# A change to a kernel

A Trainium2 kernel in raw Bass. Each change is traced through the code before it is run; then its result is given, and at the end why.

## The inputs

From the reference program:

~~~python
kernel_name = 'mk_cond_seq_d2_seqx_r4_6b415d'
~~~

The reference program's inputs, by name, type and shape:

~~~text
x: float32 [32, 64, 256]
cond_256: float32 [32, 64]
L0_cond_norm_w: float32 [256, 64]
L0_cond_up_w: float32 [2048, 256]
L0_cond_down_w: float32 [256, 1024]
L1_cond_Wd: float32 [128, 256]
L1_cond_bd: float32 [128]
L1_cond_Wu: float32 [256, 128]
L1_cond_bu: float32 [256]
L1_cond_Wdd: float32 [32768, 64]
L1_cond_bdd: float32 [32768]
L1_cond_Wdu: float32 [32768, 64]
L1_cond_bdu: float32 [32768]
~~~

## The kernel

This version passes the check below.

~~~python
import concourse.bass as bass
from concourse import mybir
from contextlib import ExitStack
def build_program(nc, x, cond, norm_w, up_w, down_w, Wd, bd, Wu, bu, Wdd, bdd, Wdu, bdu, out):
    fp32, fp32r, bf16, i32 = mybir.dt.float32, mybir.dt.float32r, mybir.dt.bfloat16, mybir.dt.int32
    ALU, ACT, AX = mybir.AluOpType, mybir.ActivationFunctionType, mybir.AxisListType
    P = 128
    B, L, D = x.shape
    H = cond.shape[1]
    F = down_w.shape[1]
    N = Wd.shape[0]
    T = B * L // P
    BT = P // L
    KD = D // P
    KF = F // P
    FC = 512
    CH = F // FC
    G = P // 32
    HH = H // 32
    ND = N // T
    NU = D // T
    EPS, DELTA_SCALE, QMAX = 1e-6, 0.1, 127.0
    ROUND = 1.5 * 2.0 ** 23
    assert (P, B, L, D, H, F, N) == (128, 32, 64, 256, 64, 1024, 128)
    x_rows = x.rearrange("(t a) l d -> (a l) t d", a=BT)
    out_rows = out.rearrange("(t a) l d -> (a l) t d", a=BT)
    wdd_v = Wdd.rearrange("(c q p r) h -> c p q (r h)", q=ND // G, p=P, r=D // 32)
    wdu_v = Wdu.rearrange("(c q p r) h -> c p q (r h)", q=NU // G, p=P, r=N // 32)
    ctx = ExitStack()
    with ctx:
        def sb(name, shape, dt=fp32):
            return ctx.enter_context(nc.sbuf_tensor(name, shape, dt))
        def pb(name, shape, dt=fp32):
            return ctx.enter_context(nc.psum_tensor(name, shape, dt))
        def sem(name):
            return ctx.enter_context(nc.semaphore(name))
        ident = sb("ident", [P, P])
        ident16 = sb("ident16", [P, P], bf16)
        ones = sb("ones", [P, P])
        x_sb = sb("x_sb", [P, T * D])
        x1b = x_sb
        x1T = sb("x1T", [P, T * KD * P])
        upT_hi = sb("upT_hi", [P, KD, 2 * F], fp32r)
        upT_lo = sb("upT_lo", [P, KD, 2 * F], fp32r)
        wqT = sb("wqT", [P, KF, D], bf16)
        WdT = sb("WdT", [P, KD, B, N])
        WuT = sb("WuT", [P, B, D])
        base_d = sb("base_d", [P, KD, N])
        base_u = sb("base_u", [P, D])
        nat_d = sb("nat_d", [P, 2, ND * D * H // P])
        nat_u = sb("nat_u", [P, 2, NU * N * H // P])
        tr_d = sb("tr_d", [P, HH, ND // G, D])
        tr_u = sb("tr_u", [P, HH, NU // G, N])
        cdiag = sb("cdiag", [P, HH, G, B])
        cond4 = sb("cond4", [P, H])
        cond4T = sb("cond4T", [P, HH, B])
        cT = sb("cT", [H, B])
        normT = sb("normT", [H, D])
        norm_sb = sb("norm_sb", [P, KD, H])
        scaleT = sb("scaleT", [P, KD, B])
        bd_sb = sb("bd_sb", [P, 1])
        bu_sb = sb("bu_sb", [P, D])
        sumsq = sb("sumsq", [P, T])
        var = sb("var", [P, T])
        nhvar = sb("nhvar", [P, T])
        rms = sb("rms", [P, T])
        newton = sb("newton", [P, T])
        first_gelu = sb("first_gelu", [P, 1])
        wabs = sb("wabs", [P, 1])
        wmean = sb("wmean", [P, 1])
        wscale = sb("wscale", [P, 1])
        xr = [sb(f"xr{u}", [P, D]) for u in range(2)]
        hT32 = sb("hT32", [P, KD, P])
        hT_hi = [sb(f"hT_hi{u}", [P, KD, P], fp32r) for u in range(2)]
        hT_lo = [sb(f"hT_lo{u}", [P, KD, P], fp32r) for u in range(2)]
        gel = sb("gel", [P, CH, FC])
        hid = sb("hid", [P, F])
        hidr = sb("hidr", [P, F])
        q16 = [sb(f"q16_{u}", [P, F], bf16) for u in range(2)]
        qT = [sb(f"qT{u}", [P, KF, P], bf16) for u in range(2)]
        amax = sb("amax", [P, 1])
        step = [sb(f"step{u}", [P, 1]) for u in range(2)]
        istep = sb("istep", [P, 1])
        ystep = [sb(f"ystep{u}", [P, 1]) for u in range(2)]
        x1 = [sb(f"x1_{u}", [P, D]) for u in range(2)]
        dnc = [sb(f"dnc{u}", [P, N]) for u in range(2)]
        dn = [sb(f"dn{u}", [P, P]) for u in range(2)]
        down_nat = sb("down_nat", [P, KD, F])
        down16 = sb("down16", [P, KD, F], bf16)
        junk = sb("junk", [P, D], bf16)
        wd_nat = hidr[:, 0:D]
        bdd_nat = hidr[:, D:2 * D]
        wu_nat = hidr[:, 2 * D:3 * D].rearrange("p (k n) -> p k n", n=N)
        bdu_nat = hidr[:, 3 * D:4 * D].rearrange("p (k n) -> p k n", n=N)
        up_nat = x1T[:, :].rearrange("p (k d) -> p k d", d=D)
        val_ps = [pb(f"val_ps{c}", [P, FC]) for c in range(CH)]
        gate_ps = [pb(f"gate_ps{c}", [P, FC]) for c in range(CH)]
        w_ps = pb("w_ps", [P, 512])
        y_ps = pb("y_ps", [P, 512])
        t_ps = pb("t_ps", [P, 512])
        gen_ps = pb("gen_ps", [P, 512])
        scale_ps = y_ps[:, 384:384 + KD * B].rearrange("p (k b) -> p k b", b=B)
        wqT_ps = [ps[:, :].bitcast(bf16).rearrange("p (k m) -> p k m", m=P) for ps in (y_ps, w_ps)]
        base_ps = y_ps
        up_T_ps = [val_ps[1], gate_ps[1], val_ps[0], gen_ps,
                   val_ps[1], gate_ps[1], w_ps, t_ps]
        dn_ps = [val_ps[0], gate_ps[0]]
        up_ps = [val_ps[1], gate_ps[1]]
        dnT_ps = gen_ps
        s_cond_in = sem("s_cond_in")
        s_norm_in = sem("s_norm_in")
        s_bias_in = sem("s_bias_in")
        s_base_in = sem("s_base_in")
        s_x_in = [sem(f"s_x_in{g}") for g in range(3)]
        s_up_in = [sem(f"s_up_in{k}") for k in range(2)]
        s_down_in = sem("s_down_in")
        s_wdd_in = [sem(f"s_wdd_in{u}") for u in range(2)]
        s_wdu_in = [sem(f"s_wdu_in{u}") for u in range(2)]
        s_ident = sem("s_ident")
        s_pool = sem("s_pool")
        s_dve = sem("s_dve")
        s_cn_T = sem("s_cn_T")
        s_cn_sb = sem("s_cn_sb")
        s_scale_ps = sem("s_scale_ps")
        s_scale = sem("s_scale")
        s_sumsq = sem("s_sumsq")
        s_var = sem("s_var")
        s_guess = sem("s_guess")
        s_newton = sem("s_newton")
        s_rms = sem("s_rms")
        s_upT_ps = sem("s_upT_ps")
        s_upT_hi = sem("s_upT_hi")
        s_upT_lo = sem("s_upT_lo")
        s_wabs = sem("s_wabs")
        s_wsum = sem("s_wsum")
        s_wscale = sem("s_wscale")
        s_wsteps = sem("s_wsteps")
        s_ternary = sem("s_ternary")
        s_down16 = sem("s_down16")
        s_wqT_ps = sem("s_wqT_ps")
        s_wqT = sem("s_wqT")
        s_base = sem("s_base")
        s_baseT_ps = sem("s_baseT_ps")
        s_baseT = sem("s_baseT")
        s_cdiag = sem("s_cdiag")
        s_xr = sem("s_xr")
        s_xT_ps = sem("s_xT_ps")
        s_hT32 = sem("s_hT32")
        s_hT_hi = sem("s_hT_hi")
        s_hT_lo = sem("s_hT_lo")
        s_u = sem("s_u")
        s_gel = sem("s_gel")
        s_hid = sem("s_hid")
        s_amax = sem("s_amax")
        s_step = sem("s_step")
        s_istep = sem("s_istep")
        s_ystep = sem("s_ystep")
        s_hidr = sem("s_hidr")
        s_q = sem("s_q")
        s_qT = [sem(f"s_qT{u}") for u in range(2)]
        s_y = sem("s_y")
        s_x1 = sem("s_x1")
        s_x1b = sem("s_x1b")
        s_x1T_ps = sem("s_x1T_ps")
        s_x1T = sem("s_x1T")
        s_tr_d = sem("s_tr_d")
        s_tr_u = sem("s_tr_u")
        s_gd_ps = sem("s_gd_ps")
        s_gu_ps = sem("s_gu_ps")
        s_gd = sem("s_gd")
        s_gu = sem("s_gu")
        s_dn_ps = sem("s_dn_ps")
        s_dnc = sem("s_dnc")
        s_dnT_ps = sem("s_dnT_ps")
        s_dn = sem("s_dn")
        s_up_ps = sem("s_up_ps")
        s_fin = sem("s_fin")
        s_out = sem("s_out")
        NEWTON = 3
        UPG = 4
        UPN = 2 * F // P * KD // UPG
        XG = [0, 2, 4, T]
        LAG = 5
        block = ctx.enter_context(nc.Block())
        def early(t, n):
            return isinstance(t, int) and t < n
        def over_tiles(engine, tile):
            for t in range(2):
                tile(t, t)
            with engine.Fori(2, T - 3, 2) as i:
                for u in range(2):
                    tile(i + u, u)
            for t in range(T - 2, T):
                tile(t, t % 2)
        def has_chunk(c):
            return not (isinstance(c, int) and c >= T)
        def has_next(t):
            return not (isinstance(t, int) and t + 1 == T)
        def up_block(k):
            return ((1 - k // 2 % 2) * 2 + k // 4) * UPG, k % KD
        @block.sync
        def _(sp):
            def load_d(c, u):
                if not early(c, 2):
                    sp.wait_ge(s_tr_d, c - 1)
                sp.dma_start(nat_d[:, u, :].rearrange("p (q m) -> p q m", q=ND // G),
                             wdd_v[c]).then_inc(s_wdd_in[u], 16)
            def load_u(c, u):
                if not early(c, 2):
                    sp.wait_ge(s_tr_u, c - 1)
                sp.dma_start(nat_u[:, u, :].rearrange("p (q m) -> p q m", q=NU // G),
                             wdu_v[c]).then_inc(s_wdu_in[u], 16)
            x_v = x_sb[:, :].rearrange("p (t d) -> p t d", d=D)
            up_v = up_w.rearrange("(g c j p) d -> c p g j d", p=P, c=CH, j=UPG)
            up_nat_v = up_nat.rearrange("p (g c j) d -> p c g j d", c=CH, j=UPG)
            def load_x(g):
                sp.dma_start(x_v[:, XG[g]:XG[g + 1], :], x_rows[:, XG[g]:XG[g + 1], :]).then_inc(s_x_in[g], 16)
            load_x(0)
            sp.dma_start(norm_sb[:, :, :], norm_w.rearrange("(k p) h -> p k h", p=P)).then_inc(s_norm_in, 16)
            for g in range(2):
                sp.dma_start(up_nat_v[:, 0, g], up_v[0][:, g]).then_inc(s_up_in[0], 16)
            load_d(0, 0)
            load_u(0, 0)
            for g in range(2):
                sp.dma_start(up_nat_v[:, 1, g], up_v[1][:, g]).then_inc(s_up_in[1], 16)
            sp.dma_start(wd_nat[:, :], Wd).then_inc(s_base_in, 16)
            sp.dma_start(bdd_nat[:, :], bdd.rearrange("(n d) -> n d", d=D)).then_inc(s_base_in, 16)
            sp.dma_start(wu_nat[:, :, :], Wu.rearrange("(k p) n -> p k n", p=P)).then_inc(s_base_in, 16)
            sp.dma_start(bdu_nat[:, :, :], bdu.rearrange("(k p n) -> p k n", p=P, n=N)).then_inc(s_base_in, 16)
            load_x(1)
            load_d(1, 1)
            sp.dma_start(down_nat[:, :, :], down_w.rearrange("(k p) f -> p k f", p=P)).then_inc(s_down_in, 16)
            load_u(1, 1)
            load_x(2)
            sp.dma_start(bd_sb[:, :], bd[:, None]).then_inc(s_bias_in, 16)
            sp.dma_start(bu_sb[:, :], bu[None, :].to_broadcast((P, D))).then_inc(s_bias_in, 16)
            def transpose_q(t, u):
                sp.wait_ge(s_down_in, 16)
                sp.wait_ge(s_q, t + 1)
                sp.dma_start_transpose(qT[u][:, :, :], q16[u][:, :]).then_inc(s_qT[u], 16)
            def tile(t, u):
                if not early(t, 1):
                    transpose_q(t - 1, 1 - u)
                if has_chunk(t + 2):
                    load_d(t + 2, u)
                    load_u(t + 2, u)
            over_tiles(sp, tile)
            transpose_q(T - 1, 1)
            for t in range(T):
                sp.wait_ge(s_fin, t + 1)
                sp.dma_start(out_rows[:, t, :], x1b[:, t * D:t * D + D]).then_inc(s_out, 16)
            sp.wait_ge(s_out, 16 * T)
        @block.gpsimd
        def _(pool):
            nc.gpsimd.memset(ones[:, :], 1.0).then_inc(s_pool, 1)
            nc.gpsimd.memset(cdiag[:, :, :, :], 0.0).then_inc(s_cdiag, 1)
            pool.wait_ge(s_pool, 1)
            nc.gpsimd.affine_select(out=ident[:, :], in_=ones[:, :], compare_op=ALU.is_equal, fill=0.0,
                                    base=0, pattern=[[-1, P]], channel_multiplier=1).then_inc(s_ident, 1)
            pool.wait_ge(s_ident, 1)
            nc.gpsimd.tensor_copy(ident16[:, :], ident[:, :]).then_inc(s_ident, 1)
            def normalise(t, u):
                pool.wait_ge(s_rms, sum(not early(t, g) for g in XG[:-1]))
                if not early(t, 2):
                    pool.wait_ge(s_xT_ps, t - 1)
                nc.gpsimd.tensor_tensor(xr[u][:, :], x_sb[:, bass.ds(t * D, D)],
                                        rms[:, bass.ds(t, 1)].to_broadcast((P, D)), ALU.mult).then_inc(s_xr, 1)
            def add_bu(t, u):
                pool.wait_ge(s_bias_in, 16 * 2)
                pool.wait_ge(s_x1, t + 1)
                nc.gpsimd.tensor_tensor(x1b[:, bass.ds(t * D, D)], x1[u][:, :], bu_sb[:, :],
                                        ALU.add).then_inc(s_x1b, 1)
            def tile(t, u):
                if not (isinstance(t, int) and t + 2 >= T):
                    normalise(t + 2, u)
                if not early(t, 2):
                    add_bu(t - 2, u)
                if early(t, 1):
                    pool.wait_ge(s_wscale, 1)
                    nc.gpsimd.tensor_scalar(down_nat[:, :, :], down_nat[:, :, :], wscale[:, :], ROUND,
                                            ALU.mult, ALU.add).then_inc(s_wsteps, 1)
                elif early(t, 2):
                    refine_rms(2)
            def refine_rms(group):
                cut = slice(XG[group], XG[group + 1])
                v, y, z = nhvar[:, cut], rms[:, cut], newton[:, cut]
                pool.wait_ge(s_guess, group + 1)
                base = (group - 1) * (4 * NEWTON - 1)
                for n in range(NEWTON):
                    nc.gpsimd.tensor_tensor(z, y, y, ALU.mult).then_inc(s_newton, 1)
                    pool.wait_ge(s_newton, base + 4 * n + 1)
                    nc.gpsimd.tensor_tensor(z, z, v, ALU.mult).then_inc(s_newton, 1)
                    pool.wait_ge(s_newton, base + 4 * n + 2)
                    nc.gpsimd.tensor_scalar(z, z, 1.5, None, ALU.add).then_inc(s_newton, 1)
                    pool.wait_ge(s_newton, base + 4 * n + 3)
                    nc.gpsimd.tensor_tensor(y, y, z, ALU.mult).then_inc(s_rms if n == NEWTON - 1 else s_newton, 1)
                    if n < NEWTON - 1:
                        pool.wait_ge(s_newton, base + 4 * n + 4)
            for t in range(2):
                normalise(t, t)
            refine_rms(1)
            over_tiles(pool, tile)
            for t in range(T - 2, T):
                add_bu(t, t % 2)
        @block.scalar
        def _(act):
            act.dma_start(cond4[:, :], cond[None, :, :].to_broadcast((G, B, H))).then_inc(s_cond_in, 16)
            act.wait_ge(s_pool, 1)
            nc.scalar.activation(first_gelu[:, :], ones[:, 0:1], ACT.Gelu)
            def square_sums(first, last):
                act.wait_ge(s_x_in[sum(first >= g for g in XG[1:])], 16)
                for t in range(first, last):
                    if t:
                        act.wait_ge(s_sumsq, t)
                    nc.scalar.activation(junk[:, :], x_sb[:, t * D:t * D + D], ACT.Square,
                                         accum_out=sumsq[:, t:t + 1]).then_inc(s_sumsq, 1)
            def variance(group):
                cut = slice(XG[group], XG[group + 1])
                act.wait_ge(s_sumsq, XG[group + 1])
                nc.scalar.activation(var[:, cut], sumsq[:, cut], ACT.Copy, scale=1.0 / D, bias=EPS)
                nc.scalar.activation(nhvar[:, cut], sumsq[:, cut], ACT.Copy, scale=-0.5 / D,
                                     bias=-0.5 * EPS).then_inc(s_var, 1)
            def hT_high(t, u):
                act.wait_ge(s_hT32, t + 1)
                if not early(t, 2):
                    act.wait_ge(s_u, CH * (t - 1))
                nc.scalar.activation(hT_hi[u][:, :, :], hT32[:, :, :], ACT.Copy).then_inc(s_hT_hi, 1)
            def gelu(t, c):
                act.wait_ge(s_u, CH * t + c + 1)
                if not early(t, 1):
                    act.wait_ge(s_hid, CH * (t - 1) + c + 1)
                nc.scalar.activation(gel[:, c, :], gate_ps[c][:, :], ACT.Gelu).then_inc(s_gel, 1)
            def copy_x1T(t):
                act.wait_ge(s_x1T_ps, t + 1)
                nc.scalar.activation(x1T[:, bass.ds(t * KD * P, KD * P)], y_ps[:, 0:KD * P],
                                     ACT.Copy).then_inc(s_x1T, 1)
            def quantise(t):
                act.wait_ge(s_istep, t + 1)
                if not early(t, 1):
                    act.wait_ge(s_q, t)
                nc.scalar.activation(hidr[:, :], hid[:, :], ACT.Copy, scale=istep[:, :],
                                     bias=ROUND).then_inc(s_hidr, 1)
            def high_part(k):
                act.wait_ge(s_upT_ps, k + 1)
                blk, kd = up_block(k)
                nc.scalar.activation(upT_hi[:, kd, blk * P:(blk + UPG) * P], up_T_ps[k][:, :],
                                     ACT.Copy).then_inc(s_upT_hi, 1)
            def tile(t, u):
                if early(t, 1):
                    for k in range(UPN // 2, UPN):
                        high_part(k)
                gelu(t, 0)
                if early(t, 2) and not early(t, 1):
                    act.wait_ge(s_ternary, 1)
                    nc.scalar.activation(down16[:, :, :], down_nat[:, :, :], ACT.Copy,
                                         bias=-ROUND).then_inc(s_down16, 1)
                if early(t, 1):
                    act.wait_ge(s_baseT_ps, 1)
                    nc.scalar.activation(base_d[:, :, :].rearrange("p k n -> p (k n)"), base_ps[:, 0:KD * N], ACT.Copy)
                    nc.scalar.activation(base_u[:, :], base_ps[:, KD * N:KD * N + D], ACT.Copy).then_inc(s_baseT, 1)
                    square_sums(XG[1], XG[2])
                    variance(1)
                if not early(t, 2):
                    copy_x1T(t - 2)
                if has_next(t):
                    hT_high(t + 1, 1 - u)
                if early(t, 1):
                    act.wait_ge(s_down_in, 16)
                    nc.scalar.activation(down16[:, :, :], down_nat[:, :, :], ACT.Abs,
                                         accum_out=wabs[:, :]).then_inc(s_wabs, 1)
                if early(t, 2) and not early(t, 1):
                    for k in range(KD):
                        act.wait_ge(s_wqT_ps, k + 1)
                        nc.scalar.activation(wqT[:, :, k * P:(k + 1) * P], wqT_ps[k],
                                             ACT.Copy).then_inc(s_wqT, 1)
                gelu(t, 1)
                if early(t, 2) and not early(t, 1):
                    square_sums(XG[2] + 4, XG[2] + 8)
                if has_next(t):
                    quantise(t)
                if early(t, 1):
                    square_sums(XG[2], XG[2] + 4)
                elif early(t, 2):
                    square_sums(XG[2] + 8, T)
                    variance(2)
            square_sums(0, XG[1])
            variance(0)
            act.wait_ge(s_scale_ps, 1)
            nc.scalar.activation(scaleT[:, :, :], scale_ps, ACT.Copy, bias=1.0).then_inc(s_scale, 1)
            for k in range(UPN // 2):
                high_part(k)
                if k == 0:
                    hT_high(0, 0)
            over_tiles(act, tile)
            def copy_dn(t, u):
                act.wait_ge(s_dn_ps, t + 1)
                if not early(t, 2):
                    act.wait_ge(s_dnT_ps, t - 1)
                nc.scalar.activation(dnc[u][:, :], dn_ps[u][:, 0:N], ACT.Copy).then_inc(s_dnc, 1)
            def relu(t, u):
                act.wait_ge(s_dnT_ps, t + 1)
                if not early(t, 2):
                    act.wait_ge(s_up_ps, t - 1)
                nc.scalar.activation(dn[u][:, :], dnT_ps[:, 0:P], ACT.Relu, bias=bd_sb[:, :]).then_inc(s_dn, 1)
            act.wait_ge(s_bias_in, 16 * 2)
            head = LAG + 3
            for t in range(head):
                copy_dn(t, t % 2)
                if t:
                    relu(t - 1, 1 - t % 2)
                if t == 1:
                    quantise(T - 1)
                if t == 2:
                    copy_x1T(T - 2)
                if t == LAG + 2:
                    copy_x1T(T - 1)
            with act.Fori(head, T - 1, 2) as i:
                for u in range(2):
                    copy_dn(i + u, u)
                    relu(i + u - 1, 1 - u)
            relu(T - 1, 1)
        @block.vector
        def _(dve):
            chain = [0]
            def link(ins):
                chain[0] += 1
                ins.then_inc(s_dve, 1)
                dve.wait_ge(s_dve, chain[0])
            def guess_rms(group):
                dve.wait_ge(s_var, group + 1)
                cut = slice(XG[group], XG[group + 1])
                nc.vector.tensor_scalar(rms[:, cut].bitcast(i32), var[:, cut].bitcast(i32), -0.5, float(0x5f3759df),
                                        ALU.mult, ALU.add).then_inc(s_guess, 1)
            def refine_rms():
                cut = slice(0, XG[1])
                v, y, z = nhvar[:, cut], rms[:, cut], newton[:, cut]
                dve.wait_ge(s_guess, 1)
                for n in range(NEWTON):
                    link(nc.vector.tensor_tensor(z, y, y, ALU.mult))
                    link(nc.vector.tensor_tensor(z, z, v, ALU.mult))
                    last_step = nc.vector.scalar_tensor_tensor(y, z, 1.5, y, ALU.add, ALU.mult)
                    if n < NEWTON - 1:
                        link(last_step)
                last_step.then_inc(s_rms, 1)
            def hT_scale(t):
                dve.wait_ge(s_xT_ps, t + 1)
                if not early(t, 1):
                    dve.wait_ge(s_hT_hi, t)
                    dve.wait_ge(s_hT_lo, t)
                nc.vector.tensor_tensor(
                    hT32[:, :, :].rearrange("p k (a l) -> p k a l", a=BT),
                    t_ps[:, 0:KD * P].rearrange("p (k a l) -> p k a l", k=KD, a=BT),
                    scaleT[:, :, bass.ds(t * BT, BT)].unsqueeze(3).to_broadcast((P, KD, BT, L)),
                    ALU.mult).then_inc(s_hT32, 1)
            def hT_low(t, u):
                dve.wait_ge(s_hT_hi, t + 1)
                if not early(t, 2):
                    dve.wait_ge(s_u, CH * (t - 1))
                nc.vector.tensor_tensor(hT_lo[u][:, :, :], hT32[:, :, :], hT_hi[u][:, :, :].bitcast(fp32),
                                        ALU.subtract).then_inc(s_hT_lo, 1)
            def transpose_d(c, u, loads):
                dve.wait_ge(s_wdd_in[u], 16 * loads)
                if not early(c, 1):
                    dve.wait_ge(s_gd_ps, c)
                for k in range(HH):
                    src = nat_d[:, u, :].rearrange("p (q r k h) -> p k q r h", k=HH, h=32, q=ND // G)
                    dst = tr_d[:, k, :, :].rearrange("p q (l r) -> p q r l", l=32)
                    last = nc.vector.transpose(dst, src[:, k])
                last.then_inc(s_tr_d, 1)
            def transpose_u(c, u, loads):
                dve.wait_ge(s_wdu_in[u], 16 * loads)
                if not early(c, 1):
                    dve.wait_ge(s_gu_ps, c)
                for k in range(HH):
                    src = nat_u[:, u, :].rearrange("p (q r k h) -> p k q r h", k=HH, h=32, q=NU // G)
                    dst = tr_u[:, k, :, :].rearrange("p q (l r) -> p q r l", l=32)
                    last = nc.vector.transpose(dst, src[:, k])
                last.then_inc(s_tr_u, 1)
            def weights_d(c):
                dve.wait_ge(s_gd_ps, c + 1)
                nc.vector.tensor_tensor(
                    WdT[:, :, :, bass.ds(c * ND, ND)].rearrange("p k b n -> p k n b"),
                    gen_ps[:, :].rearrange("p (k n b) -> p k n b", k=KD, b=B),
                    base_d[:, :, bass.ds(c * ND, ND)].unsqueeze(3).to_broadcast((P, KD, ND, B)),
                    ALU.add).then_inc(s_gd, 1)
            def weights_u(c):
                dve.wait_ge(s_gu_ps, c + 1)
                nc.vector.tensor_tensor(
                    WuT[:, :, bass.ds(c * NU, NU)].rearrange("p b d -> p d b"),
                    gen_ps[:, :].rearrange("p (d b) -> p d b", b=B),
                    base_u[:, bass.ds(c * NU, NU)].unsqueeze(2).to_broadcast((P, NU, B)),
                    ALU.add).then_inc(s_gu, 1)
            def hidden(t, c):
                dve.wait_ge(s_gel, CH * t + c + 1)
                if c == 0 and not early(t, 1):
                    dve.wait_ge(s_hidr, t)
                nc.vector.tensor_tensor(hid[:, c * FC:c * FC + FC], val_ps[c][:, :], gel[:, c, :],
                                        ALU.mult).then_inc(s_hid, 1)
            def residual(t, u):
                nc.vector.tensor_tensor(ystep[u][:, :], step[u][:, :], wmean[:, :], ALU.mult).then_inc(s_ystep, 1)
                dve.wait_ge(s_ystep, t + 1)
                dve.wait_ge(s_y, t + 1)
                if not early(t, 2):
                    dve.wait_ge(s_x1T_ps, t - 1)
                    dve.wait_ge(s_x1b, t - 1)
                nc.vector.scalar_tensor_tensor(x1[u][:, :], y_ps[:, 0:D], ystep[u][:, :],
                                               x_sb[:, bass.ds(t * D, D)], ALU.mult, ALU.add).then_inc(s_x1, 1)
            def low_part(k):
                dve.wait_ge(s_upT_hi, k + 1)
                blk, kd = up_block(k)
                nc.vector.tensor_tensor(upT_lo[:, kd, blk * P:(blk + UPG) * P], up_T_ps[k][:, :],
                                        upT_hi[:, kd, blk * P:(blk + UPG) * P].bitcast(fp32),
                                        ALU.subtract).then_inc(s_upT_lo, 1)
            dve.wait_ge(s_cond_in, 16)
            link(nc.vector.transpose(cond4T[:, :, :], cond4[:, :].rearrange("p (k h) -> p k h", h=32)))
            dve.wait_ge(s_cdiag, 1)
            for g in range(G):
                q = slice(32 * g, 32 * g + 32)
                nc.vector.tensor_scalar(cdiag[q, :, g, :], cond4T[q, :, :], DELTA_SCALE, None,
                                        ALU.mult).then_inc(s_cdiag, 1)
            dve.wait_ge(s_cn_T, 1)
            nc.vector.tensor_copy(cT[:, :], y_ps[0:H, 0:B])
            nc.vector.tensor_copy(normT[:, :], y_ps[0:H, P:P + D]).then_inc(s_cn_sb, 1)
            guess_rms(0)
            refine_rms()
            dve.wait_ge(s_scale, 1)
            hT_scale(0)
            low_part(0)
            hT_low(0, 0)
            low_part(1)
            low_part(2)
            low_part(3)
            transpose_d(0, 0, 1)
            transpose_u(0, 0, 1)
            dve.wait_ge(s_base_in, 16 * 4)
            nc.vector.scalar_tensor_tensor(wd_nat, bdd_nat, DELTA_SCALE, wd_nat, ALU.mult, ALU.add)
            nc.vector.scalar_tensor_tensor(wu_nat, bdu_nat, DELTA_SCALE, wu_nat, ALU.mult, ALU.add).then_inc(s_base, 1)
            for k in range(UPN // 2, UPN):
                low_part(k)
            def quantised(t, u):
                dve.wait_ge(s_hidr, t + 1)
                if not early(t, 2):
                    dve.wait_ge(s_qT[u], 16 * (t // 2))
                nc.vector.tensor_scalar(q16[u][:, :], hidr[:, :], -ROUND, QMAX, ALU.add,
                                        ALU.min).then_inc(s_q, 1)
            def tile(t, u):
                hidden(t, 0)
                if early(t, 1):
                    dve.wait_ge(s_baseT, 1)
                weights_d(t)
                if has_next(t):
                    hT_scale(t + 1)
                    hT_low(t + 1, 1 - u)
                    if early(t, 1):
                        guess_rms(1)
                    transpose_d(t + 1, 1 - u, (t + 1) // 2 + 1)
                hidden(t, 1)
                if early(t, 1):
                    dve.wait_ge(s_wsum, 1)
                    link(nc.vector.tensor_scalar(wmean[:, :], y_ps[:, 0:1], 1.0 / (D * F), 1e-5, ALU.mult, ALU.max))
                    nc.vector.reciprocal(wscale[:, :], wmean[:, :]).then_inc(s_wscale, 1)
                dve.wait_ge(s_hid, CH * (t + 1))
                nc.vector.tensor_reduce(amax[:, :], hid[:, :], AX.X, ALU.max,
                                        apply_absolute_value=True).then_inc(s_amax, 1)
                dve.wait_ge(s_amax, t + 1)
                nc.vector.tensor_scalar(step[u][:, :], amax[:, :], 1e-5, 1.0 / QMAX, ALU.max,
                                        ALU.mult).then_inc(s_step, 1)
                dve.wait_ge(s_step, t + 1)
                nc.vector.reciprocal(istep[:, :], step[u][:, :]).then_inc(s_istep, 1)
                weights_u(t)
                if has_next(t):
                    quantised(t, u)
                if early(t, 1):
                    dve.wait_ge(s_wsteps, 1)
                    nc.vector.tensor_scalar(down_nat[:, :, :], down_nat[:, :, :], ROUND - 1.0, ROUND + 1.0,
                                            ALU.max, ALU.min).then_inc(s_ternary, 1)
                if not early(t, 1):
                    residual(t - 1, 1 - u)
                if has_next(t):
                    transpose_u(t + 1, 1 - u, (t + 1) // 2 + 1)
                if early(t, 2) and not early(t, 1):
                    guess_rms(2)
            over_tiles(dve, tile)
            def finish(t, u):
                dve.wait_ge(s_up_ps, t + 1)
                dve.wait_ge(s_x1b, t + 1)
                nc.vector.tensor_tensor(x1b[:, bass.ds(t * D, D)], up_ps[u][:, 0:D], x1b[:, bass.ds(t * D, D)],
                                        ALU.add).then_inc(s_fin, 1)
            for t in range(LAG):
                if t == 1:
                    quantised(T - 1, 1)
                finish(t, t % 2)
            residual(T - 1, 1)
            finish(LAG, LAG % 2)
            with dve.Fori(LAG + 1, T - 1, 2) as i:
                for u in range(2):
                    finish(i + u, u)
        @block.tensor
        def _(pe):
            def warm_up(n):
                for _ in range(n):
                    nc.tensor.matmul(gate_ps[0][:, 0:P], ident16[:, :], ident16[:, :], start=True, stop=True)
            pe.wait_ge(s_ident, 2)
            warm_up(20)
            pe.wait_ge(s_cond_in, 16)
            pe.wait_ge(s_norm_in, 16)
            nc.tensor.transpose(y_ps[0:H, 0:B], cond4[0:B, :], ident[0:B, 0:B])
            for k in range(KD):
                last = nc.tensor.transpose(y_ps[0:H, P + k * P:2 * P + k * P], norm_sb[:, k, :], ident[:, :])
            last.then_inc(s_cn_T, 1)
            warm_up(8)
            pe.wait_ge(s_cn_sb, 1)
            for k in range(KD):
                last = nc.tensor.matmul(scale_ps[:, k, :], normT[:, k * P:k * P + P], cT[:, :],
                                        start=True, stop=True)
            last.then_inc(s_scale_ps, 1)
            warm_up(16)
            def transpose_up(k):
                blk, kd = up_block(k)
                pe.wait_ge(s_up_in[k // (UPN // 2)], 16 * 2)
                for j in range(UPG):
                    last = nc.tensor.transpose(up_T_ps[k][:, j * P:j * P + P],
                                               up_nat[:, blk + j, kd * P:kd * P + P], ident[:, :])
                last.then_inc(s_upT_ps, 1)
            def transpose_base():
                pe.wait_ge(s_base, 1)
                pe.wait_ge(s_scale, 1)
                for k in range(KD):
                    nc.tensor.transpose(base_ps[:, k * N:k * N + N], wd_nat[:, k * P:k * P + P], ident[:, :])
                for k in range(KD):
                    last = nc.tensor.transpose(base_ps[:, KD * N + k * P:KD * N + k * P + P], wu_nat[:, k, :],
                                               ident[:, :])
                last.then_inc(s_baseT_ps, 1)
            def transpose_x(t, u):
                pe.wait_ge(s_xr, t + 1)
                if early(t, 2):
                    if t:
                        pe.wait_ge(s_upT_lo, UPN)
                else:
                    pe.wait_ge(s_hT32, t)
                for k in range(KD):
                    last = nc.tensor.transpose(t_ps[:, k * P:k * P + P], xr[u][:, k * P:k * P + P], ident[:, :])
                last.then_inc(s_xT_ps, 1)
            def up(t, u, c):
                if not early(t, 1):
                    pe.wait_ge(s_hid, CH * (t - 1) + c + 1)
                if c == 0:
                    pe.wait_ge(s_hT_lo, t + 1)
                for n, (ps, col) in enumerate(((gate_ps[c], F + c * FC), (val_ps[c], c * FC))):
                    if early(t, 1):
                        pe.wait_ge(s_upT_lo, 2 * (2 * c + n + 1))
                    terms = [(a, w, k) for k in range(KD)
                             for a, w in ((hT_hi, upT_hi), (hT_hi, upT_lo), (hT_lo, upT_hi))]
                    for n, (a, w, k) in enumerate(terms):
                        last = nc.tensor.matmul(ps[:, :], a[u][:, k, :], w[:, k, col:col + FC],
                                                start=n == 0, stop=n == len(terms) - 1)
                last.then_inc(s_u, 1)
            def transpose_w(k):
                pe.wait_ge(s_down16, 1)
                pe.wait_ge(s_wscale, 1)
                for f in range(KF):
                    last = nc.tensor.transpose(wqT_ps[k][:, f, :], down16[:, k, f * P:f * P + P], ident16[:, :])
                last.then_inc(s_wqT_ps, 1)
            def down(t, u):
                pe.wait_ge(s_qT[u], 16 * (t // 2 + 1))
                if early(t, 1):
                    pe.wait_ge(s_wqT, KD)
                else:
                    pe.wait_ge(s_x1T, t)
                for k in range(KF):
                    last = nc.tensor.matmul(y_ps[:, 0:D], qT[u][:, k, :], wqT[:, k, :],
                                            start=k == 0, stop=k == KF - 1)
                last.then_inc(s_y, 1)
            def generate_d(c):
                pe.wait_ge(s_tr_d, c + 1)
                if not early(c, 1):
                    pe.wait_ge(s_gu, c)
                for kd in range(KD):
                    for q in range(ND // G):
                        at = (kd * (ND // G) + q) * P
                        for k in range(HH):
                            last = nc.tensor.matmul(gen_ps[:, at:at + P], tr_d[:, k, q, kd * P:kd * P + P],
                                                    cdiag[:, k, :, :].rearrange("p g b -> p (g b)"),
                                                    start=k == 0, stop=k == HH - 1)
                last.then_inc(s_gd_ps, 1)
            def generate_u(c):
                pe.wait_ge(s_tr_u, c + 1)
                pe.wait_ge(s_gd, c + 1)
                for q in range(NU // G):
                    for k in range(HH):
                        last = nc.tensor.matmul(gen_ps[:, q * P:q * P + P], tr_u[:, k, q, :],
                                                cdiag[:, k, :, :].rearrange("p g b -> p (g b)"),
                                                start=k == 0, stop=k == HH - 1)
                last.then_inc(s_gu_ps, 1)
            def transpose_x1(t, u):
                pe.wait_ge(s_x1, t + 1)
                for k in range(KD):
                    last = nc.tensor.transpose(y_ps[:, k * P:k * P + P], x1[u][:, k * P:k * P + P], ident[:, :])
                last.then_inc(s_x1T_ps, 1)
            for k in range(UPN // 2):
                transpose_up(k)
                if k == 0:
                    transpose_x(0, 0)
            warm_up(20)
            def tile(t, u):
                up(t, u, 0)
                if early(t, 1):
                    for k, (free, n) in enumerate(((s_upT_lo, 1), (s_upT_lo, 2), (None, 0), (s_hT32, 1))):
                        if free:
                            pe.wait_ge(free, n)
                        transpose_up(UPN // 2 + k)
                    transpose_base()
                    pe.wait_ge(s_cdiag, 1 + G)
                generate_d(t)
                if not early(t, 2):
                    transpose_x1(t - 2, u)
                if has_next(t):
                    transpose_x(t + 1, 1 - u)
                up(t, u, 1)
                if early(t, 1):
                    generate_u(0)
                    pe.wait_ge(s_baseT, 1)
                    pe.wait_ge(s_wabs, 1)
                    nc.tensor.matmul(y_ps[:, 0:1], ones[:, :], wabs[:, :], start=True, stop=True).then_inc(s_wsum, 1)
                elif early(t, 2):
                    for k in range(KD):
                        transpose_w(k)
                    generate_u(1)
                    down(0, 0)
                else:
                    generate_u(t)
                    down(t - 1, 1 - u)
            over_tiles(pe, tile)
            def l1_down(t):
                pe.wait_ge(s_x1T, t + 1)
                if t >= 2:
                    pe.wait_ge(s_dnc, t - 1)
                else:
                    pe.wait_ge(s_hid, CH * T - 1)
                for k in range(KD):
                    for a in range(BT):
                        at = (t * KD + k) * P + a * L
                        last = nc.tensor.matmul(dn_ps[t % 2][a * L:a * L + L, 0:N], x1T[:, at:at + L],
                                                WdT[:, k, t * BT + a, :], start=k == 0, stop=k == KD - 1)
                last.then_inc(s_dn_ps, 1)
            def l1_transpose(t):
                pe.wait_ge(s_dnc, t + 1)
                if t:
                    pe.wait_ge(s_dn, t)
                else:
                    pe.wait_ge(s_gu, T)
                nc.tensor.transpose(dnT_ps[:, 0:P], dnc[t % 2][:, :], ident[:, :]).then_inc(s_dnT_ps, 1)
            def l1_up(t):
                pe.wait_ge(s_dn, t + 1)
                if t >= 2:
                    pe.wait_ge(s_fin, t - 1)
                else:
                    pe.wait_ge(s_hid, CH * T)
                for a in range(BT):
                    last = nc.tensor.matmul(up_ps[t % 2][a * L:a * L + L, 0:D], dn[t % 2][:, a * L:a * L + L],
                                            WuT[:, t * BT + a, :], start=True, stop=True)
                last.then_inc(s_up_ps, 1)
            pe.wait_ge(s_gd, T)
            for t in range(T + 2):
                if t < T:
                    l1_down(t)
                if 1 <= t <= T:
                    l1_transpose(t - 1)
                if t >= 2:
                    l1_up(t - 2)
                if t == 2:
                    transpose_x1(T - 2, 0)
                if t == LAG + 1:
                    down(T - 1, 1)
                if t == LAG + 2:
                    transpose_x1(T - 1, 1)
_INS = ["x", "cond_256", "L0_cond_norm_w", "L0_cond_up_w", "L0_cond_down_w", "L1_cond_Wd", "L1_cond_bd",
        "L1_cond_Wu", "L1_cond_bu", "L1_cond_Wdd", "L1_cond_bdd", "L1_cond_Wdu", "L1_cond_bdu"]
def kernel(**inputs):
    import numpy as _np
    import concourse.bacc as _bacc
    from concourse import mybir as _mybir
    from concourse.bass_utils import run_bass_kernel_spmd as _run
    nc = _bacc.Bacc("TRN2", target_bir_lowering=False, num_devices=1)
    arrays, args = {}, []
    for name in _INS:
        a = _np.ascontiguousarray(inputs[name])
        arrays[f"in_{name}"] = a
        args.append(nc.dram_tensor(f"in_{name}", a.shape, _mybir.dt.from_np(a.dtype), kind="ExternalInput").ap())
    shape = inputs["x"].shape
    args.append(nc.dram_tensor("out_0", shape, _mybir.dt.float32, kind="ExternalOutput").ap())
    build_program(nc, *args)
    r = _run(nc, [arrays], core_ids=[0])
    return r.results[0]["out_0"]
~~~

## The check

Each version is built for the chip and then run in the instruction-level simulator with its race detector on. The run must end, and the outputs must be finite and agree with the reference within bounds. A version can fail by a data race, a semaphore race, a deadlock, NaN or inf, wrong values, a read of memory that it has not written, or a refusal by the build. The simulator fills memory that was never written with NaN and refuses most reads of bytes that still belong to an earlier tile.

## Change 1, to the kernel above

~~~diff
--- before.py
+++ after.py
@@ -69,7 +69,8 @@
         wabs = sb("wabs", [P, 1])
         wmean = sb("wmean", [P, 1])
         wscale = sb("wscale", [P, 1])
-        xr = [sb(f"xr{u}", [P, D]) for u in range(2)]
+        xs = [sb(f"xs{u}", [P, D]) for u in range(2)]
+        rms_t = [sb(f"rms_t{u}", [P, 1]) for u in range(2)]
         hT32 = sb("hT32", [P, KD, P])
         hT_hi = [sb(f"hT_hi{u}", [P, KD, P], fp32r) for u in range(2)]
         hT_lo = [sb(f"hT_lo{u}", [P, KD, P], fp32r) for u in range(2)]
@@ -143,7 +144,8 @@
         s_baseT_ps = sem("s_baseT_ps")
         s_baseT = sem("s_baseT")
         s_cdiag = sem("s_cdiag")
-        s_xr = sem("s_xr")
+        s_xs = sem("s_xs")
+        s_rms_t = sem("s_rms_t")
         s_xT_ps = sem("s_xT_ps")
         s_hT32 = sem("s_hT32")
         s_hT_hi = sem("s_hT_hi")
@@ -215,21 +217,21 @@
             up_nat_v = up_nat.rearrange("p (g c j) d -> p c g j d", c=CH, j=UPG)
             def load_x(g):
                 sp.dma_start(x_v[:, XG[g]:XG[g + 1], :], x_rows[:, XG[g]:XG[g + 1], :]).then_inc(s_x_in[g], 16)
-            load_x(0)
             sp.dma_start(norm_sb[:, :, :], norm_w.rearrange("(k p) h -> p k h", p=P)).then_inc(s_norm_in, 16)
             for g in range(2):
                 sp.dma_start(up_nat_v[:, 0, g], up_v[0][:, g]).then_inc(s_up_in[0], 16)
+            load_x(0)
             load_d(0, 0)
-            load_u(0, 0)
             for g in range(2):
                 sp.dma_start(up_nat_v[:, 1, g], up_v[1][:, g]).then_inc(s_up_in[1], 16)
+            load_u(0, 0)
             sp.dma_start(wd_nat[:, :], Wd).then_inc(s_base_in, 16)
             sp.dma_start(bdd_nat[:, :], bdd.rearrange("(n d) -> n d", d=D)).then_inc(s_base_in, 16)
             sp.dma_start(wu_nat[:, :, :], Wu.rearrange("(k p) n -> p k n", p=P)).then_inc(s_base_in, 16)
             sp.dma_start(bdu_nat[:, :, :], bdu.rearrange("(k p n) -> p k n", p=P, n=N)).then_inc(s_base_in, 16)
             load_x(1)
+            sp.dma_start(down_nat[:, :, :], down_w.rearrange("(k p) f -> p k f", p=P)).then_inc(s_down_in, 16)
             load_d(1, 1)
-            sp.dma_start(down_nat[:, :, :], down_w.rearrange("(k p) f -> p k f", p=P)).then_inc(s_down_in, 16)
             load_u(1, 1)
             load_x(2)
             sp.dma_start(bd_sb[:, :], bd[:, None]).then_inc(s_bias_in, 16)
@@ -259,22 +261,30 @@
                                     base=0, pattern=[[-1, P]], channel_multiplier=1).then_inc(s_ident, 1)
             pool.wait_ge(s_ident, 1)
             nc.gpsimd.tensor_copy(ident16[:, :], ident[:, :]).then_inc(s_ident, 1)
-            def normalise(t, u):
+            def stage_x(t, u):
+                for g in (1,) if early(t, XG[2]) else (1, 2):
+                    pool.wait_ge(s_x_in[g], 16)
+                if not early(t, 4):
+                    pool.wait_ge(s_xT_ps, t - 1)
+                nc.gpsimd.tensor_copy(xs[u][:, :], x_sb[:, bass.ds(t * D, D)]).then_inc(s_xs, 1)
+            def take_rms(t, u):
                 pool.wait_ge(s_rms, sum(not early(t, g) for g in XG[:-1]))
                 if not early(t, 2):
-                    pool.wait_ge(s_xT_ps, t - 1)
-                nc.gpsimd.tensor_tensor(xr[u][:, :], x_sb[:, bass.ds(t * D, D)],
-                                        rms[:, bass.ds(t, 1)].to_broadcast((P, D)), ALU.mult).then_inc(s_xr, 1)
+                    pool.wait_ge(s_hid, CH * (t - 1))
+                nc.gpsimd.tensor_tensor(rms_t[u][:, :], rms[:, bass.ds(t, 1)], ones[:, 0:1],
+                                        ALU.mult).then_inc(s_rms_t, 1)
             def add_bu(t, u):
                 pool.wait_ge(s_bias_in, 16 * 2)
                 pool.wait_ge(s_x1, t + 1)
                 nc.gpsimd.tensor_tensor(x1b[:, bass.ds(t * D, D)], x1[u][:, :], bu_sb[:, :],
                                         ALU.add).then_inc(s_x1b, 1)
             def tile(t, u):
-                if not (isinstance(t, int) and t + 2 >= T):
-                    normalise(t + 2, u)
                 if not early(t, 2):
                     add_bu(t - 2, u)
+                if has_chunk(t + 2):
+                    stage_x(t + 2, u)
+                if has_chunk(t + 2):
+                    take_rms(t + 2, u)
                 if early(t, 1):
                     pool.wait_ge(s_wscale, 1)
                     nc.gpsimd.tensor_scalar(down_nat[:, :, :], down_nat[:, :, :], wscale[:, :], ROUND,
@@ -297,7 +307,7 @@
                     if n < NEWTON - 1:
                         pool.wait_ge(s_newton, base + 4 * n + 4)
             for t in range(2):
-                normalise(t, t)
+                take_rms(t, t)
             refine_rms(1)
             over_tiles(pool, tile)
             for t in range(T - 2, T):
@@ -325,11 +335,12 @@
                 if not early(t, 2):
                     act.wait_ge(s_u, CH * (t - 1))
                 nc.scalar.activation(hT_hi[u][:, :, :], hT32[:, :, :], ACT.Copy).then_inc(s_hT_hi, 1)
-            def gelu(t, c):
+            def gelu(t, u, c):
                 act.wait_ge(s_u, CH * t + c + 1)
                 if not early(t, 1):
                     act.wait_ge(s_hid, CH * (t - 1) + c + 1)
-                nc.scalar.activation(gel[:, c, :], gate_ps[c][:, :], ACT.Gelu).then_inc(s_gel, 1)
+                act.wait_ge(s_rms_t, t + 1)
+                nc.scalar.activation(gel[:, c, :], gate_ps[c][:, :], ACT.Gelu, scale=rms_t[u][:, :]).then_inc(s_gel, 1)
             def copy_x1T(t):
                 act.wait_ge(s_x1T_ps, t + 1)
                 nc.scalar.activation(x1T[:, bass.ds(t * KD * P, KD * P)], y_ps[:, 0:KD * P],
@@ -349,7 +360,7 @@
                 if early(t, 1):
                     for k in range(UPN // 2, UPN):
                         high_part(k)
-                gelu(t, 0)
+                gelu(t, u, 0)
                 if early(t, 2) and not early(t, 1):
                     act.wait_ge(s_ternary, 1)
                     nc.scalar.activation(down16[:, :, :], down_nat[:, :, :], ACT.Copy,
@@ -373,7 +384,7 @@
                         act.wait_ge(s_wqT_ps, k + 1)
                         nc.scalar.activation(wqT[:, :, k * P:(k + 1) * P], wqT_ps[k],
                                              ACT.Copy).then_inc(s_wqT, 1)
-                gelu(t, 1)
+                gelu(t, u, 1)
                 if early(t, 2) and not early(t, 1):
                     square_sums(XG[2] + 4, XG[2] + 8)
                 if has_next(t):
@@ -490,12 +501,12 @@
                     gen_ps[:, :].rearrange("p (d b) -> p d b", b=B),
                     base_u[:, bass.ds(c * NU, NU)].unsqueeze(2).to_broadcast((P, NU, B)),
                     ALU.add).then_inc(s_gu, 1)
-            def hidden(t, c):
+            def hidden(t, u, c):
                 dve.wait_ge(s_gel, CH * t + c + 1)
                 if c == 0 and not early(t, 1):
                     dve.wait_ge(s_hidr, t)
-                nc.vector.tensor_tensor(hid[:, c * FC:c * FC + FC], val_ps[c][:, :], gel[:, c, :],
-                                        ALU.mult).then_inc(s_hid, 1)
+                nc.vector.scalar_tensor_tensor(hid[:, c * FC:c * FC + FC], val_ps[c][:, :], rms_t[u][:, :],
+                                               gel[:, c, :], ALU.mult, ALU.mult).then_inc(s_hid, 1)
             def residual(t, u):
                 nc.vector.tensor_tensor(ystep[u][:, :], step[u][:, :], wmean[:, :], ALU.mult).then_inc(s_ystep, 1)
                 dve.wait_ge(s_ystep, t + 1)
@@ -521,8 +532,6 @@
             dve.wait_ge(s_cn_T, 1)
             nc.vector.tensor_copy(cT[:, :], y_ps[0:H, 0:B])
             nc.vector.tensor_copy(normT[:, :], y_ps[0:H, P:P + D]).then_inc(s_cn_sb, 1)
-            guess_rms(0)
-            refine_rms()
             dve.wait_ge(s_scale, 1)
             hT_scale(0)
             low_part(0)
@@ -530,6 +539,8 @@
             low_part(1)
             low_part(2)
             low_part(3)
+            guess_rms(0)
+            refine_rms()
             transpose_d(0, 0, 1)
             transpose_u(0, 0, 1)
             dve.wait_ge(s_base_in, 16 * 4)
@@ -544,7 +555,7 @@
                 nc.vector.tensor_scalar(q16[u][:, :], hidr[:, :], -ROUND, QMAX, ALU.add,
                                         ALU.min).then_inc(s_q, 1)
             def tile(t, u):
-                hidden(t, 0)
+                hidden(t, u, 0)
                 if early(t, 1):
                     dve.wait_ge(s_baseT, 1)
                 weights_d(t)
@@ -554,7 +565,7 @@
                     if early(t, 1):
                         guess_rms(1)
                     transpose_d(t + 1, 1 - u, (t + 1) // 2 + 1)
-                hidden(t, 1)
+                hidden(t, u, 1)
                 if early(t, 1):
                     dve.wait_ge(s_wsum, 1)
                     link(nc.vector.tensor_scalar(wmean[:, :], y_ps[:, 0:1], 1.0 / (D * F), 1e-5, ALU.mult, ALU.max))
@@ -614,7 +625,7 @@
                 last = nc.tensor.matmul(scale_ps[:, k, :], normT[:, k * P:k * P + P], cT[:, :],
                                         start=True, stop=True)
             last.then_inc(s_scale_ps, 1)
-            warm_up(16)
+            warm_up(6)
             def transpose_up(k):
                 blk, kd = up_block(k)
                 pe.wait_ge(s_up_in[k // (UPN // 2)], 16 * 2)
@@ -632,14 +643,19 @@
                                                ident[:, :])
                 last.then_inc(s_baseT_ps, 1)
             def transpose_x(t, u):
-                pe.wait_ge(s_xr, t + 1)
+                if early(t, 2):
+                    pe.wait_ge(s_x_in[0], 16)
+                    src = x_sb[:, t * D:t * D + D]
+                else:
+                    pe.wait_ge(s_xs, t - 1)
+                    src = xs[u]
                 if early(t, 2):
                     if t:
                         pe.wait_ge(s_upT_lo, UPN)
                 else:
                     pe.wait_ge(s_hT32, t)
                 for k in range(KD):
-                    last = nc.tensor.transpose(t_ps[:, k * P:k * P + P], xr[u][:, k * P:k * P + P], ident[:, :])
+                    last = nc.tensor.transpose(t_ps[:, k * P:k * P + P], src[:, k * P:k * P + P], ident[:, :])
                 last.then_inc(s_xT_ps, 1)
             def up(t, u, c):
                 if not early(t, 1):
@@ -701,7 +717,7 @@
                 transpose_up(k)
                 if k == 0:
                     transpose_x(0, 0)
-            warm_up(20)
+            warm_up(16)
             def tile(t, u):
                 up(t, u, 0)
                 if early(t, 1):
~~~

### Trace

1. Hunks in order.
- `xr[2]` becomes `xs[2]`, the same [P, D] fp32, plus `rms_t[2]`, [P, 1].
- `s_xr` goes; `s_xs` and `s_rms_t` arrive.
- SP: `load_x(0)` moves behind norm and up half 0, `load_u(0, 0)` behind up half 1, and the `down_nat` load ahead of `load_d(1, 1)`.
- Pool: `normalise` splits into `stage_x` (x_sb to xs) and `take_rms` (an rms column to rms_t). `add_bu` now comes first in `tile`. The prologue calls only `take_rms`.
- ACT: `gelu` takes `scale=rms_t[u]` and waits on `s_rms_t`.
- DVE: `hidden` becomes a `scalar_tensor_tensor` with rms_t. `guess_rms(0)` and `refine_rms()` move behind `low_part(3)`.
- PE: `transpose_x` reads x_sb for t<2 and xs[u] afterwards. The warm-ups shrink.

2. Space. The large buffers through `WuT` add to 1280+16384+16384+32768+4096+32768+32768 = 136448. The bases, nat, tr and cdiag bring 164096. cond4 through scaleT bring 166528; bu_sb and the five [P, T] tensors bring 167872. xs gives 169920, hT32/hi/lo 175040, gel 179136, hid and hidr 187328, q16 and qT 195520, x1 197568, dnc and dn 199616, down_nat 207808, down16 211904, junk 212416. There were 11 [P, 1] tensors and there are now 13. At 32 bytes each, an assumed padding, the total is 212832. The Trainium skill's SBUF page leaves about 208 KiB, 212992 bytes, after the descriptor scratch. That leaves 160 bytes, or more with smaller padding. The growth is 64 bytes at that padding. It fits, though with little room for reserved constants.

3. Arithmetic. Formerly h = x·rms·scaleT and up = h·W. rms is constant within a row (a partition after the matmul), so it factors out: gate = rms·gate', val = rms·val'. ACT computes func(scale·in), giving Gelu(rms·gate'). DVE computes `(val_ps * rms_t) * gel`. Row p of the output comes from column p of hT, which is row p of x, so column t of `rms` on partition p is the right factor. Neither product drops or doubles rms.

4. Operand legality. `hidden` has one PSUM tensor input, an SBUF tensor and an SBUF pointer scalar, all starting at partition 0. ACT takes a [P,1] fp32 scale. Pool touches only SBUF. PE takes fp32 x_sb slices with the fp32 `ident`. All are legal, and the new semaphore total is one greater.

5. Are x_sb bytes present at each new read? `transpose_x(0)` and `(1)` wait `s_x_in[0]` ≥ 16, and XG[0:1] covers tiles 0 and 1. `stage_x(2)` and `(3)` wait `s_x_in[1]`, which covers tiles 2 and 3. From 4 on it waits both 1 and 2. In the loop `early` is False and t+2 ≥ 4, which picks (1, 2). One DMA owns each of these semaphores, so 16 means landed. Closed.

6. xs slots. `stage_x(2,0)` makes s_xs 1, and `transpose_x(2, 0)` in PE tile 1 waits t-1 = 1. Stage 3 makes 2, and the transpose waits 2. For t=9, the eighth stage, the wait is 8. For t=15 it is 14, the last stage. Overwrite: `stage_x(4)` waits `s_xT_ps` ≥ 3, meaning transposes 0, 1, 2 are done, so xs[0] is free; t=15 waits 14, so transpose 13 is done. Parity agrees: t+2 goes with u, and t+1 with 1-u. Stages 2 and 3 are first uses.

7. rms_t slots. `take_rms(0)` waits s_rms ≥ 1, (2) waits ≥ 2, and (4) waits ≥ 3, matching XG[:-1] = [0,2,4]. The increments come from DVE once, then Pool twice; Pool passes the ≥1 waits before its own `refine_rms(1)`, so only DVE can meet them. Rewriting at t=2 waits s_hid ≥ 2, meaning both halves of hidden(0). At t=9 it waits 16, meaning tiles 0 to 7. Does this also cover ACT's reads? `hidden(t, u, c)` first waits `s_gel` ≥ 2t+c+1, so both gelus preceded it. Closed.

8. Does DVE have an order after the write of rms_t? It waits only s_gel, but that gelu itself ran after `act.wait_ge(s_rms_t, t + 1)`. The chain Pool, ACT, DVE is complete. `ones` as an operand was waited by Pool through s_pool.

9. Could Pool deadlock on the new s_hid wait? Tile 0: stage_x(2), then take_rms(2) needs hidden(0,1). That needs rms_t(0), given in the prologue, and up(0), which needs nothing later from Pool. DVE's wait on `s_wsteps` comes after hidden(0,1), so Pool reaches its down_nat scaling. Pool's `refine_rms(1)` needs `s_guess` 2. DVE gives that after hidden(0,0) and hT_scale(1), whose transpose reads x_sb directly. No Pool dependence remains there.

10. Tile 1: take_rms(3) needs s_hid 4. ACT's `s_ternary` wait follows wsteps from Pool tile 0, already issued. transpose_x(2) needs stage 2, which precedes take_rms(2). Then refine_rms(2) needs guess 3, at the end of DVE tile 1, and DVE's residual(0) there needs `s_y` from down(0,0), not Pool.

11. Middle tile t=8: add_bu(6) waits s_x1 ≥ 7, from residual(6) in DVE tile 7. stage_x(10) waits transpose 8, in PE tile 7. take_rms(10) waits hidden(8), whose factor came in Pool tile 6. Meanwhile PE tile 8 needs stage 9, from Pool tile 7 before its take_rms(9). DVE residual(7) in tile 8 needs s_x1b ≥ 6, add_bu(5) from Pool tile 7. Every edge points backward. At t=14, 15 `has_chunk` is False and only add_bu runs.

12. Moved Newton chain. DVE reaches guess_rms(0) after low_part(3). low_part needs high parts 0 to 3, and ACT issues those before its first gelu. The s_dve counts follow the new program order automatically. hT_scale no longer needs rms. ACT tile 0 first does high_part(4..7). Those need PE transposes, whose frees are upT_lo 1 and 2 and s_hT32 1, all produced earlier on DVE. No cycle.

13. Removed s_xr waits. Did they protect x_sb against `add_bu` through the x1b alias? PE reads tile 0 in transpose_x(0), reported by s_xT_ps, awaited by DVE before residual(0), awaited by add_bu(0). stage_x(t) on Pool is likewise followed by xs, transpose, hT_scale and residual before add_bu(t). Square sums reach DVE through s_var at each guess, guess_rms(2) in tile 1 preceding residual(2). That chain also proves x_sb landed for residual.

14. PSUM. t_ps for x(1) still waits upT_lo 8; later tiles wait s_hT32 ≥ t. The warm-ups write gate_ps[0], before up(0,0,0) on the same queue, and nothing reads it between. The SP reorder touches separate buffers, each with its own semaphore or a full-count wait.

15. The riskiest access is Pool's overwrite of rms_t, read by two engines. `pool.wait_ge(s_hid, CH * (t - 1))` closes it. Only the thin space margin stays uncertain. The forecast is a pass.

Verdict before the run: it passes the check (chance of passing: 90 in 100).

### Result

The version passed the check.

## Why change 1 passed

A near version deadlocked:

~~~text
DeadlockException: Deadlock detected!
simulate(): machine quiescent with 6 timeline(s) still parked — deadlock:
  The program has branches, so an instruction said to be still to come may never run.
  Core 0: PL is stuck at I-241 (RegisterAlu, just before kernel.py:274): s_rms (Sem125) is 2 and must be >= 3. Everything found on this core that adds to it has run; DVE I-628 (TensorScalarPtr, kernel.py:452) is the last in program order.
  Core 0: SP is stuck at I-104 (DmaTransposeAnt, kernel.py:242): s_q (Sem155) is 4 and must be >= 5. DVE I-798 (TensorScalarPtr, kernel.py:555) adds 1 on each pass of its loop, and DVE is stuck in that loop at I-733; 3 more instructions would add to it.
[cut]
~~~

From that version to this one:

~~~diff
--- before.py
+++ after.py
@@ -284,6 +284,4 @@
                 if has_chunk(t + 2):
                     stage_x(t + 2, u)
-                if early(t, 3) and not early(t, 2):
-                    refine_rms(2)
                 if has_chunk(t + 2):
                     take_rms(t + 2, u)
@@ -292,4 +290,6 @@
                     nc.gpsimd.tensor_scalar(down_nat[:, :, :], down_nat[:, :, :], wscale[:, :], ROUND,
                                             ALU.mult, ALU.add).then_inc(s_wsteps, 1)
+                elif early(t, 2):
+                    refine_rms(2)
             def refine_rms(group):
                 cut = slice(XG[group], XG[group + 1])
~~~

The riskiest place is the producer of the third `s_rms` increment. `take_rms` waits `pool.wait_ge(s_rms, sum(not early(t, g) for g in XG[:-1]))`, which is 3 from tile 4 on. DVE's `refine_rms()` gives the first increment, Pool's `refine_rms(1)` the second, and only `refine_rms(2)` the third. In this version `elif early(t, 2): refine_rms(2)` is emitted in the peeled trip t=1, after `take_rms(3, 1)`, which needs only 2. So 3 is reached before the loop's first `take_rms(4, 0)`.

The near version guards it with `if early(t, 3) and not early(t, 2)`, which only the integer t=2 satisfies. `over_tiles` passes integers 0, 1, 14 and 15; tile 2 onward runs inside `Fori`, where `t` is not an int and `early` returns False. The call is never emitted. The message agrees: `s_rms` "is 2 and must be >= 3" and "Everything found on this core that adds to it has run". SP's wait for `s_q` 5 is likely downstream of Pool's stop. The rule, that a Python guard chooses instructions at build time, comes from the code.

The overwrite of `rms_t` also holds: `pool.wait_ge(s_hid, CH * (t - 1))` covers DVE's read, and ACT's through `s_gel`.

On a chip. No chip run of this version is shown, and a pass in the simulator leaves that open.

The trace in hindsight. Steps 7 and 10 decided it: step 7 counts one DVE and two Pool increments against the thresholds from [0,2,4], and step 10 places `refine_rms(2)` in tile 1, after `take_rms(3)`. The trace did not spell out that an integer-only guard matching just t=2 would emit nothing, which is the near version's fault. The slot counts of steps 6 and 7 recount correctly: `s_xs` 14 and `s_xT_ps` 14 at t=15, and `s_hid` 16 at t=9. The pass settles the space doubt of step 2, whose sum recounts to 212832 bytes at its assumed padding.

To carry over. When a kernel peels tiles around a `Fori`, check that each one-off call guarded by `early` matches an integer tile that `over_tiles` really passes, and that it comes before the first wait needing its increment.
